# A change to a kernel

A Trainium2 kernel in raw Bass. Each change is traced through the code before it is run; then its result is given, and at the end why.

## The inputs

From the reference program:

~~~python
kernel_name = 'mk_dlrm_tower_d1_rec_r8_75e179'
~~~

The reference program's inputs, by name, type and shape:

~~~text
dense_ctx: float32 [2048, 16]
ids: int32 [2048, 40]
tbl_0: float32 [12500, 32]
tbl_1: float32 [125000, 32]
tbl_2: float32 [1000, 32]
tbl_3: float32 [1000, 32]
tbl_4: float32 [1250, 32]
tbl_5: float32 [1250, 32]
tbl_6: float32 [125000, 32]
tbl_7: float32 [1250, 32]
tbl_8: float32 [1250, 32]
tbl_9: float32 [1250, 32]
tbl_10: float32 [1250, 32]
tbl_11: float32 [12500, 32]
tbl_12: float32 [1000, 32]
tbl_13: float32 [1250, 32]
tbl_14: float32 [125000, 32]
tbl_15: float32 [1250, 32]
tbl_16: float32 [1250, 32]
tbl_17: float32 [1000, 32]
tbl_18: float32 [1250, 32]
tbl_19: float32 [1000, 32]
tbl_20: float32 [12500, 32]
tbl_21: float32 [12500, 32]
tbl_22: float32 [125000, 32]
tbl_23: float32 [12500, 32]
tbl_24: float32 [1000, 32]
tbl_25: float32 [1250, 32]
tbl_26: float32 [1250, 32]
tbl_27: float32 [125000, 32]
tbl_28: float32 [125000, 32]
tbl_29: float32 [12500, 32]
tbl_30: float32 [125000, 32]
tbl_31: float32 [1250, 32]
tbl_32: float32 [1000, 32]
tbl_33: float32 [1000, 32]
tbl_34: float32 [1000, 32]
tbl_35: float32 [1000, 32]
tbl_36: float32 [1000, 32]
tbl_37: float32 [1000, 32]
tbl_38: float32 [1000, 32]
tbl_39: float32 [1000, 32]
W_top1: float32 [32, 512]
b_top1: float32 [512]
W_top2: float32 [512, 256]
b_top2: float32 [256]
W_top3: float32 [256, 1]
L0_rec_W: float32 [780, 32, 32]
L0_rec_dense_w: float32 [780, 16]
L0_rec_dense_b: float32 [16]
L0_rec_gamma: float32 [16]
L0_rec_beta: float32 [16]
~~~

## The kernel

This version passes the check below. Parts that the changes do not touch are left out, as marked.

~~~python
import concourse.bass as bass
import concourse.mybir as mybir
from concourse.alu_op_type import AluOpType as ALU
from contextlib import ExitStack
F32 = mybir.dt.float32
I32 = mybir.dt.int32
BF16 = mybir.dt.bfloat16
FP16 = mybir.dt.float16
ACT = mybir.ActivationFunctionType
AX = mybir.AxisListType
FIELDS, EMB, DENSE, BATCH = 40, 32, 16, 2048
LN_EPS = 1e-3
SLOTS = 4
GROUPS = FIELDS // SLOTS
CB = 512
BT = CB // 128
CHUNKS = BATCH // CB
HID1, HID2 = 512, 256
M1, M2 = HID1 // 128, HID2 // 128
ROW = SLOTS * EMB
KINDS = ["PPGPGPGGGG"] * 2 + ["PPGPGGGGGG"] * (CHUNKS - 2)
PICK_S = [s for s in range(GROUPS) if KINDS[0][s] == "P"]
GATHER_S = [s for s in range(GROUPS) if KINDS[-1][s] == "G"]
PICK_P = 128
# ... lines 25 to 29 left out
PICKS = [(c, PICK_S.index(s)) for c in range(CHUNKS) for s in range(GROUPS) if KINDS[c][s] == "P"]
GATHERS = [(c, s) for c in range(CHUNKS) for s in range(GROUPS) if KINDS[c][s] == "G"]
PG = len(PICK_S)
PICK_V = [8, 8, 8, 10]
STAGE_AT = [sum(PICK_V[:g]) * SLOTS * EMB for g in range(PG + 1)]
PARTS = 3
PAIRS = []
for _s in range(GROUPS):
    PAIRS += [("full", _s, _q) for _q in range(_s)]
    if _s % 2:
        PAIRS.append(("diag", _s - 1, _s))
NP = len(PAIRS)
NH = 2 * NP
FIRST = [min(n for n, p in enumerate(PAIRS) if s in p[1:]) for s in range(GROUPS)]
DIAG = ((((0, 0), (0, 1), (0, 2), (1, 3)), ((3, 0), (2, 1), (2, 2), (2, 3))),
        (((1, 0), (1, 1), (3, 2), (0, 3)), ((2, 0), (3, 1), (1, 2), (3, 3))))
# ... lines 46 to 51 stand in the diff
X_COLS = 16
HOT_LEAD = 4
VECTOR_LEAD = 3
OWN_LEAD = 2
HOT_RING = 4
STAGE_SLOT = 3
assert STAGE_AT[-1] <= (X_RING - STAGE_SLOT) * BT * ROW
TURNS = CB // 32
COLS_AT = [{} for c in range(CHUNKS)]
for _c, _s in GATHERS:
# ... lines 62 to 65 left out
    elif _c > 0:
        COLS_AT[_c - 1][NP - 3] = (_c, _s)
    else:
        COLS_AT[_c][0] = (_c, _s)
PICK_AT = [{13 + n + n // 12: [(min(n // 8, 3), n - 8 * min(n // 8, 3))] for n in range(34)},
           {p: [(g, v)] for g, at in enumerate((6, 30, 40)) for v, p in enumerate([*range(at, at + 4), *range(at + 5, at + 9)])}]
OWN_PICKS = {1: [(2, 0), (2, 1), (2, 2)], 2: [(2, 3), (2, 4), (2, 5)], 3: [(2, 6), (2, 7)],
# ... lines 73 to 78 stand in the diff
    + [("layer3", 0)]
MLP_STEPS = len(MLP_KINDS)
# ... lines 81 to 87 stand in the diff
    return BLOCKS.index((c, g, v))
BLOCKS = [(c, g, v) for c, g in PICKS for v in range(PICK_V[g])]
def by_vector(c, g, v):
    if c == 0:
# ... lines 92 to 95 left out
def side_uses():
    out = [("pick", 0, 0)]
    for c in range(CHUNKS):
        for p in range(NP):
            if c == 0 and p in OWN_PICKS:
                out += [("pick", 0, g) for g, v in OWN_PICKS[p] if v == 0]
            if c > 0:
                out += [("mlp", c - 1, n) for n, places in enumerate(MLP_PLACES) if places[0] == p]
            out += [("pick", c + 1, g) for g, v in picks_at(c, p) if v == 0]
    return out
SIDE = side_uses()
def tower(nc, ids, pick_ids, wide_scratch, pick_tables, iota, base_rows, dense_ctx, table, w_pairs, dense_w, dense_b, gamma, beta, center,
          average, w1, b1, w2, b2, w3, out):
    ctx = ExitStack()
    with ctx:
        def sb(name, shape, dt=F32):
            return ctx.enter_context(nc.sbuf_tensor(name, shape, dt))
        def sem(name):
            return ctx.enter_context(nc.semaphore(name))
        index = sb("index", [128, GG, CHUNKS, TURNS], I32)
        base = sb("base", [128, GG])
        x_rows = sb("x_rows", [128, X_RING, TURNS, EMB])
        x_cols = sb("x_cols", [128, X_COLS, CB])
        w_sb = sb("w_sb", [128, W_COLS])
        parts = [sb(f"parts{g}", [PICK_P, PARTS, STAGE_AT[g + 1] - STAGE_AT[g]], BF16) for g in range(PG)]
        wide = sb("wide", [PICK_P, 2, SLOTS, CB], FP16)
        hot = sb("hot", [PICK_P, HOT_RING, SLOTS, CB], BF16)
        iota_sb = sb("iota_sb", [PICK_P, 2, 18])
        dw = sb("dw", [128, NH * 2, DENSE])
        u = sb("u", [128, U_RING, 2, CB])
        center_sb = sb("center_sb", [128, 32])
        average_sb = sb("average_sb", [128, 128])
        db = sb("db", [128, 1])
        eps = sb("eps", [128, 1])
        gamma_sb = sb("gamma_sb", [128, 1])
        beta_sb = sb("beta_sb", [128, 1])
        w1_sb = sb("w1_sb", [128, HID1])
        w2_sb = sb("w2_sb", [128, M1, HID2])
        w3_sb = sb("w3_sb", [128, M2, 32])
        b1_sb = sb("b1_sb", [128, M1])
        b2_sb = sb("b2_sb", [128, M2])
        h_sums = sb("h_sums", [128, CB])
        ln_cent = sb("ln_cent", [128, 128])
        ln_sq = sb("ln_sq", [128, 128])
        ln_root = sb("ln_root", [128, 128])
# ... lines 141 to 147 stand in the diff
        stage = x_rows[0:PICK_P, STAGE_SLOT:, :, :].rearrange("p a b n -> p (a b n)")
        tables_sb = [stage[:, STAGE_AT[g]:STAGE_AT[g + 1]] for g in range(PG)]
        t_ps = ctx.enter_context(nc.psum_tensor("t_ps", [128, T_RING, 2, CB], F32))
        side_ps = ctx.enter_context(nc.psum_tensor("side_ps", [128, CB], F32))
# ... lines 152 to 161 stand in the diff
        table_in = [sem(f"table_in{g}") for g in range(PG)]
        wide_in = [sem(f"wide_in{i}") for i in range(2)]
        part_high, part_rest, part_mid, part_low = sem("part_high"), sem("part_rest"), sem("part_mid"), sem("part_low")
        hot_dve, hot_square, hot_act, hot_used = sem("hot_dve"), sem("hot_square"), sem("hot_act"), sem("hot_used")
        pick_ok = sem("pick_ok")
        dw_in, dw_late_in, small_in = sem("dw_in"), sem("dw_late_in"), sem("small_in")
        w_in = [sem(f"w_in{i}") for i in range(len(W_CUTS) - 1)]
        dense_in, last_in, y_out = sem("dense_in"), sem("last_in"), sem("y_out")
        index_ok, cols_ok = sem("index_ok"), sem("cols_ok")
        t_ok, u_ok, summed = sem("t_ok"), sem("u_ok"), sem("summed")
# ... lines 172 to 178 stand in the diff
                 (w2_sb[:, :, :], w2.rearrange("(k p) n -> p k n", p=128)),
                 (w3_sb[:, :, :], w3), (b1_sb[:, :], b1), (b2_sb[:, :], b2)]
        def half_no(c, p, half):
            return c * NH + 2 * p + half + 1
        def pair_no(c, p):
            return c * NP + p + 1
        def group_no(c, s):
            return PICKS.index((c, PICK_S.index(s))) + 1 if KINDS[c][s] == "P" else GATHERS.index((c, s)) + 1
        def group_ok(c, s):
            return pick_ok if KINDS[c][s] == "P" else cols_ok
        def iota_of(g, v):
# ... lines 190 to 195 stand in the diff
        def x_of(c, s):
            return (c * GROUPS + s) % X_COLS
        def ring_of(c, s):
            return (group_no(c, s) - 1) % X_RING
        @block.gpsimd
        def _(pool):
# ... lines 202 to 218 left out
        def _(sp):
            def load_wide(c, g):
# ... lines 221 to 226 left out
                sp.dma_start(wide[:, n % 2, :, :].rearrange("p r n -> p (r n)"),
                             wide_scratch[n:n + 1, :].to_broadcast([PICK_P, SLOTS * CB])).then_inc(wide_in[n % 2], 16)
# ... lines 229 to 233 left out
            def load_w(i):
                sp.dma_start(w_sb[:, W_CUTS[i]:W_CUTS[i + 1]], w_pairs[:, W_CUTS[i]:W_CUTS[i + 1]]).then_inc(w_in[i], 16)
            def load_dw(tiles, landed):
                for k in range(SLOTS):
                    src = dense_w[k:k + 1, tiles]
                    sp.dma_start(dw[k * EMB:(k + 1) * EMB, tiles, :],
                                 src.to_broadcast([EMB, src.shape[1], DENSE])).then_inc(landed, 16)
# ... lines 241 to 247 left out
            load_dw(slice(0, DW_EARLY), dw_in)
# ... lines 249 to 255 left out
            load_dw(slice(DW_EARLY, None), dw_late_in)
            for i in range(3, len(W_CUTS) - 1):
                load_w(i)
            for dst, src in small:
# ... lines 260 to 266 stand in the diff
        def _(act):
            def cols_out(c, g):
                s = PICK_S[g]
                act.wait_ge(hot_used, block_no(c, g, PICK_V[g] - 1) + 1)
                if c * GROUPS + s >= X_COLS:
                    act.wait_ge(u_ok, half_no((c * GROUPS + s - X_COLS) // GROUPS, NP - 1, 1))
                nc.scalar.activation(x_cols[:, x_of(c, s), :], pick_ps(c, g), ACT.Copy).then_inc(pick_ok, 1)
            def split_high(g, half):
                act.wait_ge(table_in[g], 16)
                nc.scalar.activation(parts[g][:, 0, half_of(g, half)], tables_sb[g][:, half_of(g, half)], ACT.Copy)\
                  .then_inc(part_high, 1)
            def split_mid(g, half):
                act.wait_ge(part_rest, 2 * g + half + 1)
                nc.scalar.activation(parts[g][:, 1, half_of(g, half)], tables_sb[g][:, half_of(g, half)], ACT.Copy)\
                  .then_inc(part_mid, 1)
            def hots(c, g, v):
# ... lines 283 to 288 left out
                nc.scalar.activation(hot[:, n % HOT_RING, :, :], wide[:, pick_n % 2, :, :], ACT.Square,
                                     bias=iota_sb[:, 1, iota_of(g, v)]).then_inc(hot_square, 1)
                act.wait_ge(hot_square, hots_made(c, g, v, False))
# ... lines 292 to 298 stand in the diff
            def load_dense(c):
                if c >= 1:
                    act.wait_ge(mlp_mm, mlp_no(c - 1, 1 + M1))
                act.dma_start(z_cols[DENSE:2 * DENSE, :], dense_ctx[c]).then_inc(dense_in, 16)
# ... lines 303 to 315 stand in the diff
                act.wait_ge(mlp_mm, mlp_no(c, n))
                if kind == "cent":
                    op = nc.scalar.activation(ln_sq[:, :], ps[:, 0:128], ACT.Square)
                elif kind == "var":
                    op = nc.scalar.activation(ln_root[:, :], ps[:, 128:256], ACT.Sqrt, bias=eps[:, 0:1])
                elif kind == "layer1":
                    op = nc.scalar.activation(hid1[:, m, :], ps, ACT.Relu, bias=b1_sb[:, m:m + 1])
                elif kind == "layer2":
                    op = nc.scalar.activation(hid2[:, m, :], ps, ACT.Relu, bias=b2_sb[:, m:m + 1])
                else:
                    if c >= 1:
                        act.wait_ge(y_out, 16 * c)
                    op = nc.scalar.activation(y_sb[:, :], ps[:, 0:128], ACT.Copy)
                op.then_inc(mlp_act, 1)
                if kind == "cent":
                    if c >= 1:
                        act.wait_ge(ln_op, c * LN_OPS)
                    nc.scalar.activation(ln_cent[:, :], ps[:, 0:128], ACT.Copy).then_inc(cent_ok, 1)
                if kind == "layer3":
                    act.wait_ge(mlp_act, mlp_no(c, n))
# ... lines 336 to 341 stand in the diff
                    split_high(g, half)
                for half in (0, 1):
                    split_mid(g, half)
# ... lines 345 to 354 left out
            for c in range(CHUNKS):
                for p in range(NP):
# ... lines 357 to 366 left out
                    if c > 0:
                        if p == 1:
                            act.wait_ge(small_in, 16 * len(small))
                            sums_out(c - 1)
                            load_dense(c - 1)
# ... lines 372 to 377 stand in the diff
                    for g, v in picks_at(c, p):
                        if v == PICK_V[g] - 1:
                            cols_out(c + 1, g)
# ... lines 381 to 413 stand in the diff
            def cols(c, s):
                times = sum((cc, s) in GATHERS for cc in range(c % 2, c + 1, 2))
                dve.wait_ge(gathered[c % 2][GATHER_S.index(s)], 16 * TURNS * times)
                nc.vector.transpose(x_cols[:, x_of(c, s), :], x_rows[:, ring_of(c, s), :, :].rearrange("p n e -> p (n e)"))\
                  .then_inc(cols_ok, 1)
            def norm_op(c, n):
                if n == 0:
                    dve.wait_ge(mlp_act, mlp_no(c, 1))
                    op = nc.vector.reciprocal(ln_rstd[:, :], ln_root[:, :])
                else:
                    dve.wait_ge(ln_op, c * LN_OPS + n)
                    dve.wait_ge(cent_ok, c + 1)
                    if c >= 1:
# ... lines 427 to 432 stand in the diff
                                        parts[g][:, 0, half_of(g, half)], ALU.subtract).then_inc(part_rest, 1)
            def split_low(g, half):
                dve.wait_ge(part_mid, 2 * g + half + 1)
                nc.vector.tensor_tensor(parts[g][:, 2, half_of(g, half)], tables_sb[g][:, half_of(g, half)],
                                        parts[g][:, 1, half_of(g, half)], ALU.subtract).then_inc(part_low, 1)
# ... lines 438 to 446 left out
            def field_rows(g):
                dve.wait_ge(index_in[min(g, 1)], 32 if g == 0 else 16)
                nc.vector.tensor_scalar(index[:, g, :, :], index[:, g, :, :], base[:, g:g + 1], None, ALU.add)\
# ... lines 450 to 452 left out
            nc.vector.memset(h_ps[:, :], 0.0).then_inc(memset_ok, 1)
            nc.vector.memset(eps[:, :], LN_EPS).then_inc(memset_ok, 1)
# ... lines 455 to 472 left out
            for c in range(CHUNKS):
                for p in range(NP):
# ... lines 475 to 483 left out
                    if p in COLS_AT[c]:
                        cols(*COLS_AT[c][p])
                    for g, v in picks_at(c, p + VECTOR_LEAD):
                        if by_vector(c + 1, g, v):
# ... lines 488 to 507 stand in the diff
                at = SIDE.index(use)
                if at > 0:
                    kind, c, n = SIDE[at - 1]
                    if kind == "pick":
                        pe.wait_ge(pick_ok, group_no(c, PICK_S[n]))
                    else:
                        pe.wait_ge(mlp_act, mlp_no(c, n))
            def pick(c, g, v):
# ... lines 516 to 522 left out
                for part in range(PARTS):
                    for r in range(SLOTS):
                        at = (PICK_V[g] * r + v) * EMB
                        last = nc.tensor.matmul(pick_ps(c, g)[r * EMB:(r + 1) * EMB, :], parts[g][:, part, at:at + EMB],
# ... lines 527 to 537 stand in the diff
                        r = 2 * half + i
                        rows = slice(r * EMB, (r + 1) * EMB)
                        last = nc.tensor.matmul(t_ps[:, n % T_RING, i, :], w_sb[rows, at:at + ROW],
                                                x_cols[rows, x_of(c, a), :], start=True, stop=True)
                    else:
                        w = at + half * ROW
                        for r, t in DIAG[half][i]:
                            rows, cols = slice(r * EMB, (r + 1) * EMB), slice(t * EMB, (t + 1) * EMB)
# ... lines 546 to 559 stand in the diff
                    for j in range(BT):
                        last = nc.tensor.matmul(ps[32 * j:32 * (j + 1), 0:128], w3_sb[:, k, :],
                                                hid2[:, k, j * 128:(j + 1) * 128], start=k == 0, stop=k == M2 - 1)
                return last
            def mlp_step(c, n, ps, share=0, shares=1):
                kind, m = MLP_KINDS[n]
                if kind in MLP_NEEDS and share == 0:
                    pe.wait_ge(mlp_act, mlp_no(c, MLP_NEEDS[kind]))
                if kind == "cent":
                    pe.wait_ge(h_out, c + 1)
                    for j in range(BT):
                        last = nc.tensor.matmul(ps[32 * j:32 * (j + 1), 0:128], center_sb[:, :],
                                                h_sums[:, j * 128:(j + 1) * 128], start=True, stop=True)
                elif kind == "var":
                    pe.wait_ge(cent_ok, c + 1)
                    for j in range(BT):
                        last = nc.tensor.matmul(ps[32 * j:32 * (j + 1), 128:256], average_sb[:, 32 * j:32 * (j + 1)],
                                                ln_sq[:, :], start=True, stop=True)
                elif kind == "layer1":
                    if m == 0:
                        pe.wait_ge(z_ok, BT * (c + 1))
                        pe.wait_ge(dense_in, 16 * (c + 1))
                    last = nc.tensor.matmul(ps, w1_sb[0:2 * DENSE, m * 128:(m + 1) * 128], z_cols[:, :], start=True, stop=True)
                elif kind == "layer2":
                    for k in range(share * M1 // shares, (share + 1) * M1 // shares):
                        last = nc.tensor.matmul(ps, w2_sb[:, k, m * 128:(m + 1) * 128], hid1[:, k, :],
                                                start=k == 0, stop=k == M1 - 1)
                else:
                    last = layer3(ps)
                if share == shares - 1:
                    last.then_inc(mlp_mm, 1)
# ... lines 591 to 596 left out
            for c in range(CHUNKS):
                for p in range(NP):
                    if p == 0 or max(PAIRS[p][1:]) > max(PAIRS[p - 1][1:]):
                        pe.wait_ge(group_ok(c, max(PAIRS[p][1:])), group_no(c, max(PAIRS[p][1:])))
                    for i, at in enumerate(W_CUTS[:-1]):
                        if c == 0 and at == W_START[p]:
# ... lines 603 to 605 left out
                    if c > 0:
                        for n, places in enumerate(MLP_PLACES):
                            if p in places:
                                if p == places[0]:
                                    side_free(("mlp", c - 1, n))
                                mlp_step(c - 1, n, side_ps[:, :], places.index(p), len(places))
                    if c == 0 and p in OWN_PICKS:
                        for g, v in OWN_PICKS[p]:
                            if v == 0:
                                pe.wait_ge(part_low, 2 * (g + 1))
# ... lines 616 to 621 stand in the diff
                        if c == 0 and 4 * (p - 1) == DW_EARLY:
                            pe.wait_ge(dw_late_in, 16 * SLOTS)
                        if c > 0 and p == 1:
                            pe.wait_ge(h_out, c)
                        sums(c, p - 1)
                    elif c > 0:
# ... lines 628 to 663 stand in the diff
    from concourse.bass_utils import run_bass_kernel_spmd
    arr = {k: np.asarray(v) for k, v in inputs.items()}
    w_in, dense_in = arr["L0_rec_W"], arr["L0_rec_dense_w"]
    w_pairs = np.zeros((SLOTS, EMB, W_COLS), np.float32)
    dense_w = np.zeros((SLOTS, NH * 2, DENSE), np.float32)
    def place(at, tile, fi, fj, r, s):
        lo, hi = min(fi, fj), max(fi, fj)
        pair = lo * (FIELDS - 1) - lo * (lo - 1) // 2 + hi - lo - 1
        w_pairs[r, :, at + s * EMB:at + (s + 1) * EMB] = w_in[pair] if fi < fj else w_in[pair].T
        dense_w[s, tile] = dense_in[pair]
    for p, (kind, a, b) in enumerate(PAIRS):
        if kind == "full":
            for r in range(SLOTS):
                for s in range(SLOTS):
                    place(W_START[p], 4 * p + r, FIELD_AT[SLOTS * a + r], FIELD_AT[SLOTS * b + s], r, s)
        else:
            for half, g in enumerate((a, b)):
                for i in range(2):
                    for r, s in DIAG[half][i]:
                        if r == s:
                            continue
                        place(W_START[p] + half * ROW, 4 * p + 2 * half + i, FIELD_AT[SLOTS * g + r],
# ... lines 686 to 689 left out
    ids = arr["ids"].reshape(CHUNKS, TURNS, 32, FIELDS)[:, :, :, list(GATHERED)].reshape(CHUNKS, TURNS, 32, GG, SLOTS)
    ids = ids.transpose(4, 2, 3, 0, 1).reshape(128, GG, CHUNKS, TURNS)
    pick_tables = np.zeros((PICK_P, STAGE_AT[-1]), np.float32)
    for g, fields in enumerate(PICKED):
        for r, f in enumerate(fields):
            at, table = STAGE_AT[g] + r * PICK_V[g] * EMB, arr[f"tbl_{f}"]
# ... lines 696 to 698 left out
    rows = np.concatenate([v * np.arange(PICK_P)[:, None] + np.arange(v)[None, :] for v in (8, 10)], axis=1)
# ... lines 700 to 736 left out
~~~

## The check

Each version is built for the chip and then run in the instruction-level simulator with its race detector on. The run must end, and the outputs must be finite and agree with the reference within bounds. A version can fail by a data race, a semaphore race, a deadlock, NaN or inf, wrong values, a read of memory that it has not written, or a refusal by the build. The simulator fills memory that was never written with NaN and refuses most reads of bytes that still belong to an earlier tile.

## Change 1, to the kernel above

~~~diff
--- before.py
+++ after.py
@@ -46,6 +46,12 @@
 W_START = [SLOTS * EMB * sum(1 if p[0] == "full" else 2 for p in PAIRS[:n]) for n in range(NP + 1)]
 W_COLS = W_START[-1]
 W_CUTS = [0] + [W_START[FIRST[s]] for s in (2, 4, 6, 8)] + [W_COLS]
+LAST = CHUNKS - 1
+HB, HQ = CB // 2, CB // 2 // 4
+HALVED = 41
+UNITS = ((40, 41), (42, 43), (44, 45), (46, 47))
+WITHIN = HALVED + len(UNITS)
+assert PAIRS[48] == ("full", 9, 8) and PAIRS[49][0] == "diag"
 T_RING = 3
 U_RING = 6
 X_RING = 12
@@ -73,6 +79,12 @@
              6: [(3, 0), (3, 1)], 7: [(3, 2), (3, 3)], 8: [(3, 4), (3, 5)], 9: [(3, 6)], 10: [(3, 7), (3, 8)], 11: [(3, 9)]}
 SPLIT_AT = (2, 4)
 DW_EARLY = 4 * 8
+def whole(c, p):
+    return c < LAST or p < HALVED
+def pair_at(c, p):
+    return 48 if c == LAST and p == HALVED - 1 else p
+def unit_at(p):
+    return (UNITS[p - HALVED], 0) if p < WITHIN else (UNITS[p - WITHIN - 1], 1)
 def picks_at(c, p):
     return PICK_AT[min(c, 1)].get(p, []) if c + 1 < CHUNKS else []
 MLP_KINDS = [("cent", 0), ("var", 0)] + [("layer1", m) for m in range(M1)] + [("layer2", m) for m in range(M2)] \
@@ -81,7 +93,6 @@
 MLP_PLACES = ((3,), (4,), (16,), (17,), (18,), (19,), (20, 21, 22, 23), (24, 25, 26, 27), (28,))
 MLP_NEEDS = {"var": 0, "layer2": 1 + M1, "layer3": MLP_STEPS - 2}
 LN_OPS = 2
-SPINS = (2, 2, 10, 1)
 LN_AT = {6: 0, 7: 1}
 Z_AT = 8
 def block_no(c, g, v):
@@ -141,7 +152,8 @@
         ln_rstd = sb("ln_rstd", [128, 128])
         ln_z = sb("ln_z", [128, 128])
         z_cols = sb("z_cols", [2 * DENSE, CB])
-        z_last = sb("z_last", [128, 128])
+        h_more = sb("h_more", [128, HB])
+        z_last = sb("z_last", [128, HQ])
         hid1 = sb("hid1", [128, M1, CB])
         hid2 = sb("hid2", [128, M2, CB])
         y_sb = sb("y_sb", [128, 128])
@@ -152,10 +164,9 @@
         h_ps = ctx.enter_context(nc.psum_tensor("h_ps", [128, CB], F32))
         def pick_ps(c, g):
             return t_ps[:, T_RING - 1, 0, :] if (c, g) == (0, 1) else side_ps[:, :]
-        def last_ps(n):
-            return t_ps[:, n // 2 % T_RING, n % 2, :]
-        last_hid = t_ps[:, 1:3, :, :].rearrange("p a b (m n) -> p (a b) m n", m=M1)
-        last_hid1 = hid1[:, :, :].rearrange("p m (j n) -> p j m n", j=BT)
+        a_ps, a_more_ps = h_ps[:, :], t_ps[:, 1, 0, :]
+        b_ps = t_ps[:, 1, 1, :]
+        b_hid2_ps = [side_ps[:, 0:HB], t_ps[:, 1, 0, 0:HB]]
         index_in = [sem(f"index_in{i}") for i in range(2)]
         gathered = [[sem(f"gathered{i}_{s}") for s in GATHER_S] for i in range(2)]
         ids_cast, iota_in = sem("ids_cast"), sem("iota_in")
@@ -172,7 +183,15 @@
         h_out, memset_ok = sem("h_out"), sem("memset_ok")
         mlp_mm, mlp_act, ln_op = sem("mlp_mm"), sem("mlp_act"), sem("ln_op")
         cent_ok, z_ok = sem("cent_ok"), sem("z_ok")
-        last_mm, last_act, last_dve = sem("last_mm"), sem("last_act"), sem("last_dve")
+        more_out = sem("more_out")
+        a_cent, a_var, a_hid, a_hid2, a_y = sem("a_cent"), sem("a_var"), sem("a_hid"), sem("a_hid2"), sem("a_y")
+        b_cent, b_var, b_hid, b_hid2, b_y = sem("b_cent"), sem("b_var"), sem("b_hid"), sem("b_hid2"), sem("b_y")
+        a_sq, a_centred, a_root, a_z, a_relu2 = sem("a_sq"), sem("a_centred"), sem("a_root"), sem("a_z"), sem("a_relu2")
+        b_sq, b_centred, b_root, b_z = sem("b_sq"), sem("b_centred"), sem("b_root"), sem("b_z")
+        a_rstd, a_norm, a_relu = sem("a_rstd"), sem("a_norm"), sem("a_relu")
+        b_rstd, b_norm, b_relu_act, b_relu_dve = sem("b_rstd"), sem("b_norm"), sem("b_relu_act"), sem("b_relu_dve")
+        b_relu2_act, b_relu2_dve = sem("b_relu2_act"), sem("b_relu2_dve")
+        y_copied = sem("y_copied")
         block = ctx.enter_context(nc.Block())
         small = [(center_sb[:, :], center), (average_sb[:, :], average), (db[:, :], dense_b), (gamma_sb[:, :], gamma),
                  (beta_sb[:, :], beta), (w1_sb[:, :], w1),
@@ -190,6 +209,10 @@
             return slice(v + (8 if PICK_V[g] == 10 else 0), v + (8 if PICK_V[g] == 10 else 0) + 1)
         def mlp_no(c, n):
             return c * MLP_STEPS + n + 1
+        def quarter(half):
+            return slice(half * HQ, (half + 1) * HQ)
+        def samples(half):
+            return slice(half * HB, (half + 1) * HB)
         def half_of(g, half):
             cut = (STAGE_AT[g + 1] - STAGE_AT[g]) // 2
             return slice(half * cut, (half + 1) * cut)
@@ -260,7 +283,7 @@
                 sp.dma_start(dst, src).then_inc(small_in, 16)
             for j in range(BT):
                 sp.dma_start(z_last[32 * j + DENSE:32 * j + 2 * DENSE, :],
-                             dense_ctx[CHUNKS - 1, :, j * 128:(j + 1) * 128]).then_inc(last_in, 16)
+                             dense_ctx[LAST, :, HB + j * HQ:HB + (j + 1) * HQ]).then_inc(last_in, 16)
             for c, g in PICKS[PG:]:
                 load_wide(c, g)
         @block.scalar
@@ -292,7 +315,7 @@
                 nc.scalar.activation(hot[:, n % HOT_RING, :, :], hot[:, n % HOT_RING, :, :], ACT.Relu,
                                      bias=1.0, scale=-1.0).then_inc(hot_act, 1)
             def sums_out(c):
-                act.wait_ge(summed, pair_no(c, NP - 1))
+                act.wait_ge(summed, pair_no(c, WITHIN if c == LAST else NP - 1))
                 if c >= 1:
                     act.wait_ge(mlp_mm, mlp_no(c - 1, 0))
                 nc.scalar.activation(h_sums[:, :], h_ps[:, :], ACT.Identity, bias=db[:, 0:1]).then_inc(h_out, 1)
@@ -303,13 +326,9 @@
             def norm_out(c, j):
                 act.wait_ge(ln_op, (c + 1) * LN_OPS)
                 rows = slice(32 * j, 32 * j + DENSE)
-                if c == CHUNKS - 1:
-                    dst = z_last[rows, :]
-                else:
-                    if c >= 1:
-                        act.wait_ge(mlp_mm, mlp_no(c - 1, 1 + M1))
-                    dst = z_cols[0:DENSE, j * 128:(j + 1) * 128]
-                nc.scalar.activation(dst, ln_z[rows, :], ACT.Identity, bias=beta_sb[rows, 0:1], scale=gamma_sb[rows, 0:1])\
+                if c >= 1:
+                    act.wait_ge(mlp_mm, mlp_no(c - 1, 1 + M1))
+                nc.scalar.activation(z_cols[0:DENSE, j * 128:(j + 1) * 128], ln_z[rows, :], ACT.Identity, bias=beta_sb[rows, 0:1], scale=gamma_sb[rows, 0:1])\
                   .then_inc(z_ok, 1)
             def mlp_step(c, n, ps):
                 kind, m = MLP_KINDS[n]
@@ -336,6 +355,13 @@
                     act.dma_start(out[c], y_sb[0:128:32, :]).then_inc(y_out, 16)
             act.wait_ge(index_in[0], 32)
             nc.scalar.activation(y_sb[:, 0:1], base[:, 0:1], ACT.Copy)
+            def tail_norm(half, ps, cent, var, sq, centred, root):
+                act.wait_ge(cent, 1)
+                nc.scalar.activation(ln_sq[:, quarter(half)], ps[:, 0:HQ], ACT.Square).then_inc(sq, 1)
+                act.wait_ge(ln_op, LAST * LN_OPS)
+                nc.scalar.activation(ln_cent[:, quarter(half)], ps[:, 0:HQ], ACT.Copy).then_inc(centred, 1)
+                act.wait_ge(var, 1)
+                nc.scalar.activation(ln_root[:, quarter(half)], ps[:, HQ:2 * HQ], ACT.Sqrt, bias=eps[:, 0:1]).then_inc(root, 1)
             act.wait_ge(iota_in, 16)
             for g in (0, 1):
                 for half in (0, 1):
@@ -372,6 +398,9 @@
                         if p == Z_AT:
                             for j in range(BT):
                                 norm_out(c - 1, j)
+                        if c == LAST and p == MLP_PLACES[-1][-1] + 1:
+                            act.wait_ge(mlp_mm, mlp_no(c - 1, 1 + M1))
+                            act.dma_start(z_cols[DENSE:2 * DENSE, 0:HB], dense_ctx[LAST, :, 0:HB]).then_inc(dense_in, 16)
                         for n, places in enumerate(MLP_PLACES):
                             if p == places[-1]:
                                 mlp_step(c - 1, n, side_ps[:, :])
@@ -381,33 +410,62 @@
                     for g, v in picks_at(c, p + HOT_LEAD):
                         if not by_vector(c + 1, g, v):
                             hots(c + 1, g, v)
-            sums_out(CHUNKS - 1)
-            mlp_step(CHUNKS - 1, 0, last_ps(0))
-            mlp_step(CHUNKS - 1, 1, last_ps(1))
+            sums_out(LAST)
+            tail_norm(0, a_ps, a_cent, a_var, a_sq, a_centred, a_root)
+            act.wait_ge(a_norm, 1)
+            for j in range(BT):
+                rows = slice(32 * j, 32 * j + DENSE)
+                nc.scalar.activation(z_cols[0:DENSE, j * HQ:(j + 1) * HQ], ln_z[rows, quarter(0)], ACT.Identity,
+                                     bias=beta_sb[rows, 0:1], scale=gamma_sb[rows, 0:1]).then_inc(a_z, 1)
+            act.wait_ge(summed, pair_no(LAST, NP - 1))
+            nc.scalar.activation(h_more[:, :], side_ps[:, 0:HB], ACT.Copy).then_inc(more_out, 1)
+            tail_norm(1, b_ps, b_cent, b_var, b_sq, b_centred, b_root)
+            act.wait_ge(b_norm, 1)
             for j in (0, 1):
-                norm_out(CHUNKS - 1, j)
-            act.wait_ge(last_mm, 1)
+                rows = slice(32 * j, 32 * j + DENSE)
+                nc.scalar.activation(z_last[rows, :], ln_z[rows, quarter(1)], ACT.Identity,
+                                     bias=beta_sb[rows, 0:1], scale=gamma_sb[rows, 0:1]).then_inc(b_z, 1)
+            act.wait_ge(b_hid, 1)
             for m in range(M1):
-                nc.scalar.activation(last_hid1[:, 0:2, m, :], last_hid[:, 0:2, m, :], ACT.Relu, bias=b1_sb[:, m:m + 1])\
-                  .then_inc(last_act, 1)
-            act.wait_ge(last_mm, 2)
-            nc.scalar.activation(hid2[:, 0, :], last_ps(0), ACT.Relu, bias=b2_sb[:, 0:1]).then_inc(last_act, 1)
-            act.wait_ge(last_mm, 4)
-            act.wait_ge(y_out, 16 * (CHUNKS - 1))
-            nc.scalar.activation(y_sb[:, :], last_ps(2)[:, 0:128], ACT.Copy).then_inc(last_act, 1)
-            act.wait_ge(last_act, M1 + 2)
-            act.dma_start(out[CHUNKS - 1], y_sb[0:128:32, :]).then_inc(y_out, 16)
-            act.wait_ge(y_out, 16 * CHUNKS)
+                nc.scalar.activation(hid1[:, m, HB:HB + 2 * HQ].rearrange("p (j n) -> p j n", j=2),
+                                     t_ps[:, 0, :, m * HQ:(m + 1) * HQ], ACT.Relu, bias=b1_sb[:, m:m + 1]).then_inc(b_relu_act, 1)
+            act.wait_ge(a_hid2, 1)
+            for m in range(M2):
+                nc.scalar.activation(hid2[:, m, samples(0)], a_ps[:, samples(m)], ACT.Relu, bias=b2_sb[:, m:m + 1])\
+                  .then_inc(a_relu2, 1)
+            act.wait_ge(b_hid2, 1)
+            nc.scalar.activation(hid2[:, 0, samples(1)], b_hid2_ps[0], ACT.Relu, bias=b2_sb[:, 0:1]).then_inc(b_relu2_act, 1)
+            act.wait_ge(y_out, 16 * LAST)
+            for half, (ps, y_ok) in enumerate(((a_ps, a_y), (b_ps, b_y))):
+                act.wait_ge(y_ok, 1)
+                nc.scalar.activation(y_sb[:, quarter(half)], ps[:, 0:HQ], ACT.Copy).then_inc(y_copied, 1)
+                act.wait_ge(y_copied, half + 1)
+                act.dma_start(out[LAST, 2 * half:2 * half + 2, :].rearrange("a (b n) -> (a b) n", b=2),
+                              y_sb[0:128:32, quarter(half)]).then_inc(y_out, 16)
+            act.wait_ge(y_out, 16 * (CHUNKS + 1))
         @block.vector
         def _(dve):
             def multiply(c, p, half):
-                kind, a, b = PAIRS[p]
+                kind, a, b = PAIRS[pair_at(c, p)]
                 n = half_no(c, p, half) - 1
                 dve.wait_ge(t_ok, n + 1)
                 if p == 0 or max(a, b) > max(PAIRS[p - 1][1:]):
                     dve.wait_ge(group_ok(c, max(a, b)), group_no(c, max(a, b)))
                 if n >= U_RING:
                     dve.wait_ge(summed, (n - U_RING) // 2 + 1)
+                if not whole(c, p):
+                    if p == WITHIN:
+                        (first, second), at = PAIRS[NP - 1][1:], half
+                    else:
+                        (p0, p1), at = unit_at(p)
+                        first, second = PAIRS[p0][2], PAIRS[p1][2]
+                    g = x_of(c, first)
+                    assert x_of(c, second) == g + 1
+                    x = x_cols[:, g:g + 2, samples(at)].rearrange("p (o k) s -> p o k s", o=1)
+                    nc.vector.tensor_tensor(u[:, n % U_RING].rearrange("p i (k s) -> p i k s", k=2),
+                                            t_ps[:, n % T_RING].rearrange("p i (k s) -> p i k s", k=2),
+                                            x.to_broadcast([128, 2, 2, HB]), ALU.mult).then_inc(u_ok, 1)
+                    return
                 g = x_of(c, b if kind == "full" or half else a)
                 nc.vector.tensor_tensor(u[:, n % U_RING], t_ps[:, n % T_RING],
                                         x_cols[:, g:g + 1, :].to_broadcast([128, 2, CB]), ALU.mult).then_inc(u_ok, 1)
@@ -427,6 +485,14 @@
                         dve.wait_ge(z_ok, BT * c)
                     op = nc.vector.tensor_tensor(ln_z[:, :], ln_cent[:, :], ln_rstd[:, :], ALU.mult)
                 op.then_inc(ln_op, 1)
+            def tail_norm(half, root, centred, rstd, norm):
+                dve.wait_ge(root, 1)
+                nc.vector.reciprocal(ln_rstd[:, quarter(half)], ln_root[:, quarter(half)]).then_inc(rstd, 1)
+                dve.wait_ge(rstd, 1)
+                dve.wait_ge(centred, 1)
+                dve.wait_ge(z_ok, BT * LAST)
+                nc.vector.tensor_tensor(ln_z[:, quarter(half)], ln_cent[:, quarter(half)], ln_rstd[:, quarter(half)], ALU.mult)\
+                  .then_inc(norm, 1)
             def split_rest(g, half):
                 dve.wait_ge(part_high, 2 * g + half + 1)
                 nc.vector.tensor_tensor(tables_sb[g][:, half_of(g, half)], tables_sb[g][:, half_of(g, half)],
@@ -488,20 +554,28 @@
                             hots(c + 1, g, v)
                     if c > 0 and p in LN_AT:
                         norm_op(c - 1, LN_AT[p])
-            for n in range(LN_OPS):
-                norm_op(CHUNKS - 1, n)
+                    if c == LAST and p == NP - 2:
+                        tail_norm(0, a_root, a_centred, a_rstd, a_norm)
             dve.wait_ge(small_in, 16 * len(small))
-            dve.wait_ge(ln_op, CHUNKS * LN_OPS)
+            dve.wait_ge(mlp_mm, mlp_no(LAST - 1, MLP_STEPS - 1))
+            for m in range(M1):
+                dve.wait_ge(a_hid, m // 2 + 1)
+                nc.vector.tensor_scalar(hid1[:, m, samples(0)], (a_ps if m < 2 else a_more_ps)[:, samples(m % 2)],
+                                        b1_sb[:, m:m + 1], 0.0, ALU.add, ALU.max).then_inc(a_relu, 1)
+            tail_norm(1, b_root, b_centred, b_rstd, b_norm)
+            dve.wait_ge(b_norm, 1)
             for j in (2, 3):
                 rows = slice(32 * j, 32 * j + DENSE)
-                nc.vector.tensor_scalar(z_last[rows, :], ln_z[rows, :], gamma_sb[rows, 0:1], beta_sb[rows, 0:1],
-                                        ALU.mult, ALU.add).then_inc(z_ok, 1)
-            dve.wait_ge(last_mm, 1)
+                nc.vector.tensor_scalar(z_last[rows, :], ln_z[rows, quarter(1)], gamma_sb[rows, 0:1], beta_sb[rows, 0:1],
+                                        ALU.mult, ALU.add).then_inc(b_z, 1)
+            dve.wait_ge(b_hid, 1)
             for m in range(M1):
-                nc.vector.tensor_scalar(last_hid1[:, 2:4, m, :], last_hid[:, 2:4, m, :], b1_sb[:, m:m + 1], 0.0,
-                                        ALU.add, ALU.max).then_inc(last_dve, 1)
-            dve.wait_ge(last_mm, 3)
-            nc.vector.tensor_scalar(hid2[:, 1, :], last_ps(1), b2_sb[:, 1:2], 0.0, ALU.add, ALU.max).then_inc(last_dve, 1)
+                nc.vector.tensor_scalar(hid1[:, m, HB + 2 * HQ:CB].rearrange("p (j n) -> p j n", j=2),
+                                        t_ps[:, 2, :, m * HQ:(m + 1) * HQ], b1_sb[:, m:m + 1], 0.0,
+                                        ALU.add, ALU.max).then_inc(b_relu_dve, 1)
+            dve.wait_ge(b_hid2, 2)
+            nc.vector.tensor_scalar(hid2[:, 1, samples(1)], b_hid2_ps[1], b2_sb[:, 1:2], 0.0, ALU.add, ALU.max)\
+              .then_inc(b_relu2_dve, 1)
         @block.tensor
         def _(pe):
             def side_free(use):
@@ -527,11 +601,35 @@
                                                 hot[:, n % HOT_RING, r, :], start=v == 0 and part == 0,
                                                 stop=v == PICK_V[g] - 1 and part == PARTS - 1)
                 last.then_inc(hot_used, 1)
+            def unit_half(p, half):
+                n = half_no(LAST, p, half) - 1
+                pairs, part = unit_at(p)
+                for k, pair in enumerate(pairs):
+                    a, at = PAIRS[pair][1], W_START[pair]
+                    for i in range(2):
+                        rows = slice((2 * half + i) * EMB, (2 * half + i + 1) * EMB)
+                        last = nc.tensor.matmul(t_ps[:, n % T_RING, i, samples(k)], w_sb[rows, at:at + ROW],
+                                                x_cols[rows, x_of(LAST, a), samples(part)], start=True, stop=True)
+                return last
+            def within_half(p, half):
+                n = half_no(LAST, p, half) - 1
+                for k, group in enumerate(PAIRS[NP - 1][1:]):
+                    w = W_START[NP - 1] + k * ROW
+                    for i in range(2):
+                        for r, t in DIAG[k][i]:
+                            rows, cols = slice(r * EMB, (r + 1) * EMB), slice(t * EMB, (t + 1) * EMB)
+                            last = nc.tensor.matmul(t_ps[cols, n % T_RING, i, samples(k)], w_sb[rows, w + t * EMB:w + (t + 1) * EMB],
+                                                    x_cols[rows, x_of(LAST, group), samples(half)], start=True, stop=True)
+                return last
             def products(c, p, half):
-                kind, a, b = PAIRS[p]
                 n = half_no(c, p, half) - 1
                 if n >= T_RING:
                     pe.wait_ge(u_ok, n - T_RING + 1)
+                if not whole(c, p):
+                    (within_half if p == WITHIN else unit_half)(p, half).then_inc(t_ok, 1)
+                    return
+                p = pair_at(c, p)
+                kind, a, b = PAIRS[p]
                 at = W_START[p]
                 for i in range(2):
                     if kind == "full":
@@ -546,14 +644,52 @@
                             last = nc.tensor.matmul(t_ps[cols, n % T_RING, i, :], w_sb[rows, w + t * EMB:w + (t + 1) * EMB],
                                                     x_cols[rows, x_of(c, b if half else a), :], start=True, stop=True)
                 last.then_inc(t_ok, 1)
+            def halved_sums(p, half, n):
+                for i in range(2):
+                    for k in range(2):
+                        if p == WITHIN:
+                            r, tile, part = 2 * k + i, 4 * (NP - 1) + 2 * k + i, half
+                            ps = h_ps[32 * r:32 * r + DENSE, samples(part)]
+                        else:
+                            pairs, part = unit_at(p)
+                            r = 2 * half + i
+                            tile = 4 * pairs[k] + r
+                            ps = (side_ps[32 * r:32 * r + DENSE, 0:HB] if part else h_ps[32 * r:32 * r + DENSE, samples(0)])
+                        last = nc.tensor.matmul(ps, dw[:, tile, :], u[:, n % U_RING, i, samples(k)],
+                                                start=p == WITHIN + 1 and k == 0, stop=p == WITHIN or p == NP - 1 and k == 1)
+                return last
+            def tail_cent(half, ps):
+                for j in range(BT):
+                    out_ps = ps[32 * j:32 * (j + 1), 0:HQ]
+                    last = nc.tensor.matmul(out_ps, center_sb[:, :], h_sums[:, half * HB + j * HQ:half * HB + (j + 1) * HQ],
+                                            start=True, stop=half == 0)
+                    if half:
+                        last = nc.tensor.matmul(out_ps, center_sb[:, :], h_more[:, j * HQ:(j + 1) * HQ], start=False, stop=True)
+                return last
+            def tail_var(half, ps):
+                for j in range(BT):
+                    last = nc.tensor.matmul(ps[32 * j:32 * (j + 1), HQ:2 * HQ], average_sb[:, 32 * j:32 * (j + 1)],
+                                            ln_sq[:, quarter(half)], start=True, stop=True)
+                return last
+            def tail_layer3(half, ps):
+                for k in range(M2):
+                    for j in range(BT):
+                        last = nc.tensor.matmul(ps[32 * j:32 * (j + 1), 0:HQ], w3_sb[:, k, :],
+                                                hid2[:, k, half * HB + j * HQ:half * HB + (j + 1) * HQ],
+                                                start=k == 0, stop=k == M2 - 1)
+                return last
             def sums(c, p):
                 for half in (0, 1):
                     n = half_no(c, p, half) - 1
                     pe.wait_ge(u_ok, n + 1)
+                    if not whole(c, p):
+                        last = halved_sums(p, half, n)
+                        continue
+                    pair = pair_at(c, p)
                     for i in range(2):
                         r = 2 * half + i
-                        last = nc.tensor.matmul(h_ps[32 * r:32 * r + DENSE, :], dw[:, 4 * p + r, :],
-                                                u[:, n % U_RING, i, :], start=p == 0, stop=p == NP - 1)
+                        last = nc.tensor.matmul(h_ps[32 * r:32 * r + DENSE, :], dw[:, 4 * pair + r, :],
+                                                u[:, n % U_RING, i, :], start=p == 0, stop=c < LAST and p == NP - 1)
                 last.then_inc(summed, 1)
             def layer3(ps):
                 for k in range(M2):
@@ -616,6 +752,15 @@
                             pick(0, g, v)
                     for g, v in picks_at(c, p):
                         pick(c + 1, g, v)
+                    if c == LAST and p == WITHIN + 2:
+                        pe.wait_ge(h_out, CHUNKS)
+                        tail_cent(0, a_ps).then_inc(a_cent, 1)
+                    if c == LAST and p == WITHIN + 3:
+                        pe.wait_ge(a_sq, 1)
+                        pe.wait_ge(a_centred, 1)
+                        tail_var(0, a_ps).then_inc(a_var, 1)
+                    if c == LAST and p == WITHIN + 2:
+                        pe.wait_ge(mlp_act, mlp_no(LAST - 1, MLP_STEPS - 1))
                     if p > 0:
                         if c == 0 and p == 1:
                             pe.wait_ge(dw_in, 16 * SLOTS)
@@ -628,36 +773,55 @@
                         sums(c - 1, NP - 1)
                         if c == 1:
                             pe.wait_ge(small_in, 16 * len(small))
-            def spin(times):
-                for _ in range(times):
-                    nc.tensor.matmul(side_ps[:, :], parts[0][:, 0, 0:128], parts[0][:, 0, 0:CB], start=True, stop=True)
-            sums(CHUNKS - 1, NP - 1)
-            pe.wait_ge(mlp_act, mlp_no(CHUNKS - 2, MLP_STEPS - 1))
-            spin(SPINS[0])
-            mlp_step(CHUNKS - 1, 0, last_ps(0))
-            spin(SPINS[1])
-            mlp_step(CHUNKS - 1, 1, last_ps(1))
-            spin(SPINS[2])
-            pe.wait_ge(z_ok, BT * CHUNKS)
+            pe.wait_ge(a_z, BT)
+            pe.wait_ge(a_root, 1)
+            pe.wait_ge(dense_in, 16 * CHUNKS)
+            pe.wait_ge(u_ok, half_no(LAST, NP - 2, 1))
+            for m in range(M1):
+                last = nc.tensor.matmul((a_ps if m < 2 else a_more_ps)[:, samples(m % 2)], w1_sb[0:2 * DENSE, m * 128:(m + 1) * 128],
+                                        z_cols[:, 0:HB], start=True, stop=True)
+                if m % 2:
+                    last.then_inc(a_hid, 1)
+            sums(LAST, NP - 1)
+            def a_layer2(m, ks):
+                for k in ks:
+                    pe.wait_ge(a_relu, max(k + 1, 2))
+                    last = nc.tensor.matmul(a_ps[:, samples(m)], w2_sb[:, k, m * 128:(m + 1) * 128], hid1[:, k, samples(0)],
+                                            start=k == 0, stop=k == M1 - 1)
+                return last
+            pe.wait_ge(more_out, 1)
+            tail_cent(1, b_ps).then_inc(b_cent, 1)
+            a_layer2(0, (0, 1))
+            pe.wait_ge(b_sq, 1)
+            pe.wait_ge(b_centred, 1)
+            tail_var(1, b_ps).then_inc(b_var, 1)
+            a_layer2(0, (2, 3))
+            a_layer2(1, (0,))
+            pe.wait_ge(b_z, BT)
             pe.wait_ge(last_in, 16 * BT)
             for m in range(M1):
                 for j in range(BT):
                     rows = slice(32 * j, 32 * (j + 1))
-                    last = nc.tensor.matmul(last_hid[:, j, m, :], w1_sb[rows, m * 128:(m + 1) * 128],
+                    last = nc.tensor.matmul(t_ps[:, 2 * (j // 2), j % 2, m * HQ:(m + 1) * HQ], w1_sb[rows, m * 128:(m + 1) * 128],
                                             z_last[rows, :], start=True, stop=True)
-            last.then_inc(last_mm, 1)
-            spin(SPINS[3])
+            last.then_inc(b_hid, 1)
+            a_layer2(1, (1, 2, 3)).then_inc(a_hid2, 1)
             for m in range(M2):
                 for k in range(M1):
                     if m == 0:
-                        pe.wait_ge(last_act, k + 1)
-                        pe.wait_ge(last_dve, k + 1)
-                    last = nc.tensor.matmul(last_ps(m), w2_sb[:, k, m * 128:(m + 1) * 128], hid1[:, k, :],
+                        pe.wait_ge(b_relu_act, k + 1)
+                        pe.wait_ge(b_relu_dve, k + 1)
+                    if m == 1 and k == 0:
+                        pe.wait_ge(a_relu, M1)
+                    last = nc.tensor.matmul(b_hid2_ps[m], w2_sb[:, k, m * 128:(m + 1) * 128], hid1[:, k, samples(1)],
                                             start=k == 0, stop=k == M1 - 1)
-                last.then_inc(last_mm, 1)
-            pe.wait_ge(last_act, M1 + 1)
-            pe.wait_ge(last_dve, M1 + 1)
-            layer3(last_ps(2)).then_inc(last_mm, 1)
+                last.then_inc(b_hid2, 1)
+                if m == 0:
+                    pe.wait_ge(a_relu2, M2)
+                    tail_layer3(0, a_ps).then_inc(a_y, 1)
+            pe.wait_ge(b_relu2_act, 1)
+            pe.wait_ge(b_relu2_dve, 1)
+            tail_layer3(1, b_ps).then_inc(b_y, 1)
 def kernel(**inputs):
     import numpy as np
     import concourse.bacc as bacc
~~~

### Trace

1. The hunks, in order.
   - Constants: `LAST`=3, `HB`=256, `HQ`=64, `HALVED`=41, four `UNITS`, `WITHIN`=45; `whole`, `pair_at`, `unit_at`. `SPINS` goes.
   - SBUF: `h_more` [128,256] added; `z_last` shrinks to [128,64].
   - PSUM aliases: `a_ps`=`h_ps`, `a_more_ps`=`t_ps` (1,0), `b_ps`=`t_ps` (1,1), `b_hid2_ps`= half of `side_ps` and half of (1,0).
   - Semaphores: three removed, about thirty added.
   - SP: `last_in` loads 64-column pieces.
   - ACT: `sums_out(LAST)` waits for pair 45; `norm_out` simplified; `tail_norm`; extra `dense_in` DMA at p=29; new tail with two output DMAs.
   - DVE: halved `multiply`, `tail_norm`, new relus.
   - PE: `unit_half`, `within_half`, `halved_sums`, tail matmuls; spins removed.

2. Pair order. `PAIRS` has 50 entries; s=9 starts at 40, so 40..47 are (9,0)..(9,7), 48 is (9,8), 49 is diag (8,9). In chunk 3, p=40 does pair 48, p=41..44 the units on samples 0:256, p=45 the diagonal on both halves, p=46..49 the units on samples 256:512. Every pair is covered once per half. At p=40 PE and DVE still wait for group 9, since 9 > 8. The asserts hold.

3. Multiply operands. `x_of(3,s)`=(30+s)%16: 14,15 | 0,1 | 2,3 | 4,5 and for (8,9) 6,7. Each pair is adjacent, none wraps, so `assert x_of(c, second) == g + 1` holds. `x` is [128,1,2,256], broadcast to [128,2,2,256]: three free dims, one PSUM and one SBUF input. The Trainium skill allows one PSUM tensor input on VectorE, and three 3-D patterns.

4. Product matmuls. `unit_half` writes bank (n%3,i), columns `samples(k)`, from row tile 2*half+i; both k in one bank use the same row tile. Each is `start=True` with no later accumulation, so clearing bits costs nothing.

5. Is `within_half` as clean? For bank (n,0), k=0 uses `DIAG[0][0]` = (0,0),(0,1),(0,2),(1,3) and k=1 uses `DIAG[1][0]` = (1,0),(1,1),(3,2),(0,3). Quadrant 0 is written from row tile 0, then from row tile 1, with four `i=1` matmuls between and no wait. Before, the two halves lay in different ring slots. The Trainium skill (PSUM) says two TensorE writes from different row tiles of one tiling mode into one bank and quadrant at once collide. The columns are disjoint and nothing accumulates, so in program order the values are right. The first matmul of quadrant 0 is followed by (3,0) of the other bank before (1,0), so overlap in time is possible, not certain. This stays an open risk on silicon; whether the race detector models it is not shown.

6. Sums. `halved_sums` for p=41..44: tile 4*pair+r into `h_ps` columns 0:256, no start. For p=45: r=2k+i, tile 196+2k+i, matching `place(..., 4 * p + 2 * half + i`, into `samples(half)`. For p=46..49: `side_ps`[quadrant r, 0:256], start only at p=46, k=0, once in each of the four quadrants. The zero region is bank by quadrant, so no start erases another's bits. After p=45 columns 0:256 are complete; columns 256:512 lack only the `side_ps` part.

7. Bank handover of `h_ps`. PE runs `sums(3,45)` in iteration 46, raising `summed` to 196 = `pair_no(3,45)`. ACT copies `h_sums`, `h_out` reaches 4; PE at p=47 waits for 4 before `tail_cent(0, a_ps)`. Later sums go to `side_ps`, whose chunk 2 layer3 result is released by `mlp_act` ≥ `mlp_no(2, 8)`, waited before `sums(3,46)`. `tail_var` waits for `a_sq` and `a_centred`, so ACT is out of the bank.

8. Can DVE deadlock at `tail_norm(0)` between multiplies 48 and 49? It needs `a_root`, hence `a_var`, issued by PE at p=48. PE products at 48 need `u_ok` at most 395 (n=397), from earlier multiplies. `a_sq` and `a_centred` need ACT, which has `sums_out`, `a_cent` (issued by PE at p=47) and, for `a_centred`, `ln_op` ≥ 6 (chunk 2 norm) in front. Products 49 need `u_ok` ≥ 397, from multiply 48. DVE's ring wait for n=398 is `summed` ≥ 197, raised at iteration 47. Where `products` sits in the loop is left out; placement before or after the tail block does not alter these counts. No cycle.

9. First half of the tail. ACT writes `z_cols[0:16, 0:256]` after `a_norm`; chunk 2's layer1 reads ended by the `mlp_mm` wait at p=29. `dense_in` is 48 from chunks 0..2 plus 16, matching `16 * CHUNKS`. PE waits for `u_ok` ≥ 398: n=397, the last user of slot 397%3=1, is multiplied, so (1,0) and (1,1) are free. n=398 and 399 lie in slots 2 and 0. `a_hid`=1 covers `a_ps`, 2 covers `a_more_ps`; DVE reads `a_ps` while PE writes another bank.

10. `sums(3,49)` waits for `u_ok` 400; `summed`=200 frees ACT for `h_more`. That copy reads all 128 partitions of `side_ps`, where rows 16..31 of a quadrant are not written by these M=16 matmuls. Who wrote them? `mlp_step` layer2 wrote [128,512] and layer3 rewrote 0:128 there, so they are finite, not NaN. In `h_ps` these rows were zero by the memset; now they enter `center_sb` as stale numbers. The weights on those rows are built in left-out host lines. A layout whose fields are 16 wide in 32-row quadrants suggests zeros, but the print does not prove it.

11. `tail_cent(1)`: start with `h_sums[:, 256+64j:]`, then add `h_more`, stop; the bias is in `h_sums` only. `a_layer2(0,(0,1))` waits for `a_relu` ≥ 2, by which DVE has read both halves of `a_ps`. m=0 ends (k=2,3) before m=1's `start=True` clears the bank. The `b_hid` matmuls between m=1's k=0 and k=1..3 go to slots 0 and 2, free by `u_ok` 400. Row tile j has its own bank (2*(j//2), j%2), so no row-tile clash.

12. Normalisation buffers. DVE's `ln_z` writes wait `z_ok` ≥ 12, all reads of chunk 2; ACT's `ln_cent` and `ln_root` writes follow `ln_op` ≥ 6. DVE's read of `ln_rstd` waits on `rstd`, as the skill asks for same-engine read-after-write. `b_z` gets 2 from ACT and 2 from DVE; PE waits for 4. `last_in` reaches 64.

13. Second half. ACT reads slot 0, DVE slot 2, into disjoint parts of `hid1`: 256:384 and 384:512. `b_hid2_ps[0]` overwrites `side_ps` after `more_out`; `b_hid2_ps[1]` overwrites (1,0) after `a_relu` ≥ 4. `tail_layer3(0)` waits for `a_relu2` ≥ 2, so ACT has left `a_ps`. ACT reaches those copies after `a_hid2`, which PE raises before its `b_relu_act` waits: no cycle. `tail_layer3(1)` on `b_ps` follows `b_z`, and thus ACT's root read.

14. Output. Half 0 sample 64j+n goes to out row j//2, column 64*(j%2)+n, which `"a (b n) -> (a b) n"` gives. `y_sb` is reused after `y_out` ≥ 48; each DMA waits `y_copied`. The total is 64+16=80 = `16 * (CHUNKS + 1)`. SBUF grows by 1024-256=768 bytes per partition; PSUM stays at 6+1+1=8 banks.

15. Weighing. No count or ring slot fails. This trace names two risks. The first is the row-tile overlap in `within_half`, correct by queue order and disjoint columns but dubious on silicon. The second is the stale `side_ps` rows feeding `center_sb`. The riskiest new access, reusing `h_ps` for the tail, is closed by `pe.wait_ge(h_out, CHUNKS)`. The forecast is a pass, with a bank conflict next.

Verdict before the run: it passes the check (chance of passing: 77 in 100).

### Result

The version failed with a data race.

~~~text
PsumBankConflict: PSUM bank conflict (core 0): PE WRITE(t_ps) and the earlier PE WRITE(t_ps) both use PSUM bank 0, partitions 0-31, and nothing orders them: the earlier instruction is PE instruction #3289 and engine PE is only synchronized with PE instructions through #3264. PSUM collision: two Tensor Engine matmuls from different row tiles (stationary operands at SBUF partitions 0 and 32, tiling mode 32x32) write the same PSUM bank quadrant (partitions 0-31 and 0-31) without ordering. The PE array runs different row tiles of one tiling mode concurrently; on trn2 this is NRT error 1004 (PSUM_COLLISION) at 4 or more fp32 columns per matmul and silently wrong sums at 1-2 columns.
Prior Instruction I-7728 :  PE Matmult wait:S[u_ok]>=388 out=[dt.float32@t_ps_set:[[3072, 32], [1, 256]]] in=[dt.float32@x_cols_set+3072:[[8192, 32], [1, 256]], dt.float32@w_sb_set+6784:[[7040, 32], [1, 32]]] start_tensor_calc=True stop_tensor_calc=True tile_size=(32, 32) tile_position=(0, 0) 
Current Instruction I-7736 :  PE Matmult out=[dt.float32@t_ps_set+256:[[3072, 32], [1, 256]]] in=[dt.float32@x_cols_set+265728:[[8192, 32], [1, 256]], dt.float32@w_sb_set+232192:[[7040, 32], [1, 32]]] start_tensor_calc=True stop_tensor_calc=True tile_size=(32, 32) tile_position=(32, 0) 
~~~

## Why change 1 failed

Another version passed the same check. Against the failing version (the hunks that bear on the fault; 4 others are left out):

~~~diff
--- before.py
+++ after.py
@@ -48,9 +48,10 @@
 W_CUTS = [0] + [W_START[FIRST[s]] for s in (2, 4, 6, 8)] + [W_COLS]
 LAST = CHUNKS - 1
 HB, HQ = CB // 2, CB // 2 // 4
-HALVED = 41
+HALVED = 42
 UNITS = ((40, 41), (42, 43), (44, 45), (46, 47))
-WITHIN = HALVED + len(UNITS)
+SECOND = HALVED + len(UNITS)
+assert SECOND + len(UNITS) == NP
 assert PAIRS[48] == ("full", 9, 8) and PAIRS[49][0] == "diag"
 T_RING = 3
 U_RING = 6
@@ -82,9 +83,9 @@
 def whole(c, p):
     return c < LAST or p < HALVED
 def pair_at(c, p):
-    return 48 if c == LAST and p == HALVED - 1 else p
+    return p + 8 if c == LAST and p in (40, 41) else p
 def unit_at(p):
-    return (UNITS[p - HALVED], 0) if p < WITHIN else (UNITS[p - WITHIN - 1], 1)
+    return (UNITS[p - HALVED], 0) if p < SECOND else (UNITS[p - SECOND], 1)
 def picks_at(c, p):
     return PICK_AT[min(c, 1)].get(p, []) if c + 1 < CHUNKS else []
 MLP_KINDS = [("cent", 0), ("var", 0)] + [("layer1", m) for m in range(M1)] + [("layer2", m) for m in range(M2)] \
@@ -611,22 +608,12 @@
                         last = nc.tensor.matmul(t_ps[:, n % T_RING, i, samples(k)], w_sb[rows, at:at + ROW],
                                                 x_cols[rows, x_of(LAST, a), samples(part)], start=True, stop=True)
                 return last
-            def within_half(p, half):
-                n = half_no(LAST, p, half) - 1
-                for k, group in enumerate(PAIRS[NP - 1][1:]):
-                    w = W_START[NP - 1] + k * ROW
-                    for i in range(2):
-                        for r, t in DIAG[k][i]:
-                            rows, cols = slice(r * EMB, (r + 1) * EMB), slice(t * EMB, (t + 1) * EMB)
-                            last = nc.tensor.matmul(t_ps[cols, n % T_RING, i, samples(k)], w_sb[rows, w + t * EMB:w + (t + 1) * EMB],
-                                                    x_cols[rows, x_of(LAST, group), samples(half)], start=True, stop=True)
-                return last
             def products(c, p, half):
                 n = half_no(c, p, half) - 1
                 if n >= T_RING:
                     pe.wait_ge(u_ok, n - T_RING + 1)
                 if not whole(c, p):
-                    (within_half if p == WITHIN else unit_half)(p, half).then_inc(t_ok, 1)
+                    unit_half(p, half).then_inc(t_ok, 1)
                     return
                 p = pair_at(c, p)
                 kind, a, b = PAIRS[p]
~~~

The cause is `within_half`, run in chunk 3 at p=45. It puts both halves of the diagonal pair into one ring slot, `t_ps[cols, n % T_RING, i, samples(k)]`.

For half 0, n=390, so the slot is 0 and the wait is `u_ok` ≥ 388, as printed. With i=0, k=0 the entry (0,0) of `DIAG[0][0]` writes quadrant 0 of bank 0 from row tile 0. With k=1 the entry (1,0) of `DIAG[1][0]` writes the same quadrant from row tile 1. The weight offsets 6784 and 232192 = 32·7040+6784+128 match I-7728 and I-7736. Seven matmuls and no wait stand between them.

The PSUM page and the message state the rule: different row tiles of one tiling mode may not write one bank and quadrant unordered. Disjoint columns do not help.

The kernel before the change, and `whole` pairs, give each half its own `n`. There every quadrant of a bank gets a single row tile.

The repair cures it. `HALVED = 42` and `p + 8` send pair 49 through the whole path at p=41, and `within_half` is gone.

A chip could be harmed: for such colliding writes at 256 columns the skill gives error 1004. It puts starts of concurrent tiles about 4 ns apart, so seven matmuls of spacing need not separate the two; this kernel on a chip is not run.

The trace in hindsight. Step 5 found the exact pair, (0,0) then (1,0) in bank (n,0), and quoted the right rule. It then dropped the finding: "in program order the values are right", and "whether the race detector models it is not shown". It was assumed that queue order between matmuls suffices. The PSUM page denies that for different row tiles, and the check names a race detector and counts a data race as a failure. The printed `DIAG` and the missing wait decided the case.

Step 5 also counts "four `i=1` matmuls between". There are seven: three more with i=0, then four with i=1.

Step 11 applied the rule correctly to the `b_hid` matmuls, which makes the leniency in step 5 inconsistent. Step 15 repeats it with "correct by queue order".

The second risk named, in step 10, the stale rows of `side_ps` copied into `h_more`, is not what the message reports, and no printed hunk of the repair touches it.

To carry over. When a change merges row-tiled matmuls that had separate PSUM banks into one bank, list the row tile of every write per bank and quadrant. Two different row tiles of one tiling mode in one bank and quadrant, with no wait or explicit drain between them, are a fault, even at disjoint columns.
